# A change to a kernel

A Trainium2 kernel in raw Bass. Each change is traced through the code before it is run; then its result is given, and at the end why.

## The inputs

The reference program's inputs, by name, type and shape:

~~~text
dense_ctx: float32 [512, 16]
ids: int32 [512, 39]
tbl_0: float32 [125000, 16]
tbl_1: float32 [125000, 16]
tbl_2: float32 [1250, 16]
tbl_3: float32 [1250, 16]
tbl_4: float32 [12500, 16]
tbl_5: float32 [1000, 16]
tbl_6: float32 [1250, 16]
tbl_7: float32 [125000, 16]
tbl_8: float32 [1000, 16]
tbl_9: float32 [1000, 16]
tbl_10: float32 [1000, 16]
tbl_11: float32 [1250, 16]
tbl_12: float32 [1250, 16]
tbl_13: float32 [1250, 16]
tbl_14: float32 [1250, 16]
tbl_15: float32 [1250, 16]
tbl_16: float32 [12500, 16]
tbl_17: float32 [1000, 16]
tbl_18: float32 [12500, 16]
tbl_19: float32 [1000, 16]
tbl_20: float32 [1250, 16]
tbl_21: float32 [125000, 16]
tbl_22: float32 [125000, 16]
tbl_23: float32 [125000, 16]
tbl_24: float32 [1250, 16]
tbl_25: float32 [125000, 16]
tbl_26: float32 [125000, 16]
tbl_27: float32 [1000, 16]
tbl_28: float32 [125000, 16]
tbl_29: float32 [12500, 16]
tbl_30: float32 [12500, 16]
tbl_31: float32 [1000, 16]
tbl_32: float32 [1250, 16]
tbl_33: float32 [12500, 16]
tbl_34: float32 [12500, 16]
tbl_35: float32 [125000, 16]
tbl_36: float32 [1250, 16]
tbl_37: float32 [125000, 16]
tbl_38: float32 [1250, 16]
W_top1: float32 [400, 512]
b_top1: float32 [512]
W_top2: float32 [512, 256]
b_top2: float32 [256]
W_top3: float32 [256, 1]
L0_rec_W0: float32 [128, 1521]
L0_rec_b0: float32 [128]
L0_rec_W1: float32 [128, 4992]
L0_rec_b1: float32 [128]
L0_rec_W2: float32 [128, 4992]
L0_rec_b2: float32 [128]
~~~

## The kernel

This version passes the check below.

~~~python
from contextlib import ExitStack
import concourse.bass as bass
from concourse import mybir
F32 = mybir.dt.float32
F32R = mybir.dt.float32r
I32 = mybir.dt.int32
ALU = mybir.AluOpType
ACT = mybir.ActivationFunctionType
AX = mybir.AxisListType
P = 128
BATCH, FIELDS, DIM, HID = 512, 39, 16, 128
CTX = 16
TOP1, TOP2 = 512, 256
TILE_B = P // DIM
TILES = 4
GROUP_B = TILE_B * TILES
GROUP_N = P * TILES
GROUPS = BATCH // GROUP_B
NT = GROUPS * TILES
QUARTERS = P // GROUP_B
PER_Q = -(-FIELDS // QUARTERS)
SHORT_Q = FIELDS - PER_Q * (QUARTERS - 1)
COLS = QUARTERS * PER_Q
REPS, CHUNKS = 3, 7
ROWS = REPS * FIELDS
LAST_ROWS = 2 * FIELDS
HALF = (FIELDS - 1) // 2
BANK_F = 4
BANKS = -(-FIELDS // BANK_F)
LAST_F = FIELDS - BANK_F * (BANKS - 1)
RING = 5
GRAM = FIELDS + 1
ACT_SCALES = (1, 2, 4, 5, 7, 8, 9)
DVE_SCALES = (0, 3, 6)
POOL_SUMS = ((1, 2), (4,), (7,))
DVE_SUMS = (5, 8)
TWICE = (1, 2, 4)
N_ACT, N_DVE = len(ACT_SCALES), len(DVE_SCALES)
N_POOL_SUM, N_CHAIN, N_TAIL = len(POOL_SUMS), len(DVE_SUMS), 6
SUMS_AT = {0: (("last chain", 1),), 3: (("tail", 0),), 5: (("tail", 1),), 6: (("tail", 2),), 7: (("chain", 0), ("tail", 3)), 8: (("tail", 4),), 9: (("tail", 5),)}
GRAM_AT = 3
PAIR_SLOTS = ((0, 6), (0, 9), (1, 2), (1, 5), (1, 8), (2, 1), (2, 4))
LAYER0_SLOTS = ((1, 2), (1, 5), (1, 8), (2, 1), (2, 4), (2, 7), (2, 9))
HIGH_SLOT = (3, 1)
LOW_SLOT = (3, 3)
Z0_SLOT = (3, 4)
DIMS_SLOT = (0, 3)
THREE_SLOT = (1, 9)
TURN_SLOT = (3, 3)
COPY_SLOT = (3, 4)
WARM = 24
DIMS_TURN = 7
EARLY = 3
PLAIN = 8
SPLIT_RING = 4
def fields_of(m):
    return BANK_F if m < BANKS - 1 else LAST_F
def tower(nc, dense_ctx, ids, table, bases, W_top1, b_top1, W_top2, b_top2, W_top3,
          W0, b0, W1, b1, W2, b2, out):
    ctx = ExitStack()
    with ctx:
        def sb(name, shape, dt=F32):
            return ctx.enter_context(nc.sbuf_tensor(name, shape, dt))
        def pb(name):
            return ctx.enter_context(nc.psum_tensor(name, [P, 512], F32))
        def sem(name):
            return ctx.enter_context(nc.semaphore(name))
        ident = sb("ident", [P, P])
        mask = sb("mask", [P, TILE_B])
        ids_all = sb("ids_all", [P, GROUPS, PER_Q], I32)
        one = sb("one", [P, 1])
        base = sb("base", [P, PER_Q], I32)
        idx = [sb(f"idx{u}", [P, PER_Q], I32) for u in range(2)]
        emb = [sb(f"emb{u}", [P, PER_Q, DIM]) for u in range(2)]
        embq = [sb(f"embq{u}", [P, DIM, PER_Q]) for u in range(2)]
        embt = sb("embt", [2 * GROUP_B, DIM, COLS])
        x0t = [sb(f"x0t{u}", [P, TILES, COLS]) for u in range(2)]
        x0a = sb("x0a", [P, TILES, COLS])
        x0t3 = sb("x0t3", [P, TILES, ROWS])
        x0r = sb("x0r", [ROWS, GROUP_N])
        late = sb("late", [P, CHUNKS * GROUP_N])
        x1h = [sb(f"x1h{u}", [P, GROUP_N], F32R) for u in range(2)]
        x1l = [sb(f"x1l{u}", [P, GROUP_N], F32R) for u in range(2)]
        w0t = sb("w0t", [ROWS, CHUNKS, HID])
        w1h = sb("w1h", [P, FIELDS * HID], F32R)
        w1l = sb("w1l", [P, FIELDS * HID], F32R)
        w2t = sb("w2t", [P, FIELDS, HID])
        prod = {m: [sb(f"prod{m}_{u}", [P, BANK_F * HID]) for u in range(2 if m in TWICE else 1)]
                for m in ACT_SCALES}
        acc_d = [sb(f"acc_d{u}", [P, BANK_F * HID]) for u in range(2)]
        acc_p = [sb(f"acc_p{u}", [P, BANK_F * HID]) for u in range(2)]
        x2h = [sb(f"x2h{u}", [P, HID], F32R) for u in range(2)]
        x2l = [sb(f"x2l{u}", [P, HID], F32R) for u in range(2)]
        x0h = sb("x0h", [P, TILES, COLS], F32R)
        x0l = sb("x0l", [P, TILES, COLS])
        bdiag_h = [sb(f"bdiag_h{u}", [P, TILE_B, GRAM], F32R) for u in range(2)]
        bdiag_l = [sb(f"bdiag_l{u}", [P, TILE_B, GRAM], F32R) for u in range(2)]
        gram = sb("gram", [P, GRAM, BATCH])
        z0raw = sb("z0raw", [P, BATCH])
        b0c = sb("b0c", [P, 1])
        b2c = sb("b2c", [P, 1])
        b0s = sb("b0s", [P, 1])
        b2s = sb("b2s", [P, 1])
        wt3 = sb("wt3", [P, TOP2 // P])
        bt1 = sb("bt1", [P, TOP1 // P])
        bt2 = sb("bt2", [P, TOP2 // P])
        dctx = sb("dctx", [P, BATCH // P, CTX])
        yrow = x0r[0:1, :]
        flat = gram[:, :, :].rearrange("p c b -> p (c b)")
        w1raw = flat[:, 0:FIELDS * HID]
        w2raw = flat[:, 5120:5120 + FIELDS * HID]
        w0raw = flat[:, 10240:10240 + FIELDS * FIELDS]
        w0sym = flat[:, 12288:12288 + CHUNKS * ROWS]
        pairs = late[0:ROWS, :].rearrange("p (c n) -> p c n", c=CHUNKS)
        wt1 = late[:, 0:3 * TOP1].rearrange("p (c n) -> p c n", c=3)
        wt2 = late[:, 3 * TOP1:3 * TOP1 + TOP1 // P * TOP2].rearrange("p (c n) -> p c n", n=TOP2)
        wt1c = late[0:CTX, 5 * GROUP_N:6 * GROUP_N]
        dctxt = late[0:CTX, 6 * GROUP_N:7 * GROUP_N]
        spare = [b for m in ACT_SCALES for b in prod[m]]
        z0s, z2s = spare[0:2]
        h1 = spare[2:2 + TOP1 // P]
        h2 = spare[2 + TOP1 // P:2 + TOP1 // P + TOP2 // P]
        w2h, w2l = w1h, w1l
        gram_h = [b[:, :] for b in x1h] + [w1h[:, i * BATCH:(i + 1) * BATCH] for i in range(SPLIT_RING - 2)]
        gram_l = [b[:, :] for b in x1l] + [w1l[:, i * BATCH:(i + 1) * BATCH] for i in range(SPLIT_RING - 2)]
        x0d = nc.dram_tensor("x0_scratch", [2, 2 * FIELDS, GROUP_N], F32, kind="Internal").ap()
        yb = [pb(f"yb{i}") for i in range(RING)]
        p0 = pb("p0")
        pt = pb("pt")
        pg = pb("pg")
        ids_in = sem("ids_in")
        idx_ready = sem("idx_ready")
        gathered = [sem(f"gathered{u}") for u in range(2)]
        embq_ready = sem("embq_ready")
        embt_in = sem("embt_in")
        w0_in = sem("w0_in")
        w1_in = sem("w1_in")
        w2_in = [sem(f"w2_in{h}") for h in range(2)]
        small_in = sem("small_in")
        b1_in = sem("b1_in")
        dense_in = sem("dense_in")
        consts = sem("consts")
        w0_sym = sem("w0_sym")
        w_turned = sem("w_turned")
        w_hi = sem("w_hi")
        w_lo = sem("w_lo")
        sp_waited = sem("sp_waited")
        x0a_in = sem("x0a_in")
        x0t_in = [sem(f"x0t_in{u}") for u in range(2)]
        x0t3_ready = sem("x0t3_ready")
        x0_turned = sem("x0_turned")
        x0r_ready = sem("x0r_ready")
        x0d_out = sem("x0d_out")
        rolled_in = [sem(f"rolled_in{h}") for h in range(2)]
        pairs_ready = sem("pairs_ready")
        l0_done = sem("l0_done")
        x1h_ready = sem("x1h_ready")
        x1l_ready = sem("x1l_ready")
        z0_ready = sem("z0_ready")
        bank_ready = sem("bank_ready")
        act_scaled = sem("act_scaled")
        dve_scaled = sem("dve_scaled")
        pool_summed = sem("pool_summed")
        chain_summed = sem("chain_summed")
        tail_summed = sem("tail_summed")
        x0_split = sem("x0_split")
        bdiag_ready = sem("bdiag_ready")
        gram_done = sem("gram_done")
        gram_copied = sem("gram_copied")
        w2_high = sem("w2_high")
        w2_low = sem("w2_low")
        gram_high = sem("gram_high")
        gram_low = sem("gram_low")
        gram_used = sem("gram_used")
        z2_done = sem("z2_done")
        z_ready = sem("z_ready")
        ctx_turned = sem("ctx_turned")
        bias_ready = sem("bias_ready")
        h1_done = sem("h1_done")
        h1_ready = sem("h1_ready")
        h2_done = sem("h2_done")
        h2_ready = sem("h2_ready")
        y_done = sem("y_done")
        y_ready = sem("y_ready")
        y_out = sem("y_out")
        def wait_scaled(eng, T, m):
            if m in ACT_SCALES:
                eng.wait_ge(act_scaled, T * N_ACT + ACT_SCALES.index(m) + 1)
            else:
                eng.wait_ge(dve_scaled, T * N_DVE + DVE_SCALES.index(m) + 1)
        def wait_product_free(eng, T, m):
            back = 2 if m in TWICE else 1
            if not at_least(T, back):
                return
            T = T - back
            for k, ms in enumerate(POOL_SUMS):
                if m in ms:
                    eng.wait_ge(pool_summed, T * N_POOL_SUM + k + 1)
            if m in DVE_SUMS:
                eng.wait_ge(chain_summed, T * N_CHAIN + DVE_SUMS.index(m) + 1)
            if m == BANKS - 1:
                eng.wait_ge(tail_summed, T * N_TAIL + 1)
        def product(m, t):
            return prod[m][t % len(prod[m])]
        def at_least(T, n):
            return not isinstance(T, int) or T >= n
        W_BANKS = -(-FIELDS // 4)
        W0_BANKS = -(-CHUNKS // 4)
        TURNS = W0_BANKS + 2 * W_BANKS
        W2_HALF = W_BANKS // 2
        W2_CUT = W2_HALF * 4 * HID
        def split_weights(b):
            j = PLAIN + 4 * b
            return j * HID, min(j + 4, FIELDS) * HID
        W2_SPLITS = -(-(FIELDS - PLAIN) // 4)
        w2flat = w2t[:, :, :].rearrange("p j h -> p (j h)")
        block = ctx.enter_context(nc.Block())
        @block.sync
        def _(sp):
            sp.dma_start(base[:, :], bases).then_inc(ids_in, 16)
            sp.dma_start(ids_all[:, :, :], ids).then_inc(ids_in, 16)
            sp.dma_start(w0raw, W0).then_inc(w0_in, 16)
            sp.dma_start(w1raw, W1).then_inc(w1_in, 16)
            sp.dma_start(dctx[:, :, :], dense_ctx.rearrange("(c p) n -> p c n", p=P)).then_inc(small_in, 16)
            with nc.allow_non_contiguous_dma(reason="a few bias columns"):
                sp.dma_start(wt3[:, :], W_top3.rearrange("(c p) n -> p (c n)", p=P)).then_inc(small_in, 16)
                sp.dma_start(bt1[:, :], b_top1.rearrange("(c p) -> p c", p=P)).then_inc(small_in, 16)
                sp.dma_start(bt2[:, :], b_top2.rearrange("(c p) -> p c", p=P)).then_inc(small_in, 16)
            def samples(g, u):
                for h in range(QUARTERS):
                    sp.dma_start(embt[u * GROUP_B:(u + 1) * GROUP_B, :, h * PER_Q:(h + 1) * PER_Q],
                                 embq[u][h * GROUP_B:(h + 1) * GROUP_B, :, :]).then_inc(embt_in, 16)
            def columns(dst, g, u, done):
                for t in range(TILES):
                    b = u * GROUP_B + t * TILE_B
                    sp.dma_start(dst[:, t, :], embt[b:b + TILE_B, :, :]).then_inc(done, 16)
            def store_fields(g, u):
                sp.wait_ge(x0r_ready, g + 1)
                sp.dma_start(x0d[u, :, :], x0r[0:2 * FIELDS, :]).then_inc(x0d_out, 16)
            def load_rolled(g, u):
                sp.wait_ge(x0d_out, (g + 1) * 16)
                for h, (c0, c1) in enumerate(((0, EARLY), (EARLY, CHUNKS))):
                    for q in range(REPS):
                        n = c1 - c0 - (1 if q == REPS - 1 and c1 == CHUNKS else 0)
                        first = x0d[u, c0 + CHUNKS * q:c0 + CHUNKS * q + FIELDS, :]
                        row = first.ap[0][0]
                        src = bass.AP(first.tensor, first.offset, [[row, FIELDS], [row, n], [1, GROUP_N]])
                        sp.dma_start(pairs[q * FIELDS:(q + 1) * FIELDS, c0:c0 + n, :], src).then_inc(rolled_in[h], 16)
            def early_columns(g, u):
                if at_least(g, 1):
                    sp.wait_ge(x0t3_ready, g)
                    sp.sem_inc(sp_waited, 1)
                sp.wait_ge(embt_in, (g + 1) * (16 * QUARTERS))
                columns(x0a, g, u, x0a_in)
            def prepare(g, u):
                sp.wait_ge(embq_ready, g + 1)
                samples(g, u)
                early_columns(g, u)
                store_fields(g, u)
                load_rolled(g, u)
            def period(g, u, more=2):
                if more > 0:
                    if at_least(g, 1):
                        sp.wait_ge(act_scaled, g * (TILES * N_ACT))
                        sp.sem_inc(sp_waited, 1)
                        sp.wait_ge(dve_scaled, g * (TILES * N_DVE))
                        sp.wait_ge(bdiag_ready, g * (TILES * N_DVE))
                    columns(x0t[1 - u], g + 1, 1 - u, x0t_in[1 - u])
                if more > 1:
                    prepare(g + 2, u)
            def load_w2(h):
                w = slice(h * W2_CUT, (h + 1) * W2_CUT if h == 0 else FIELDS * HID)
                sp.dma_start(w2raw[:, w], W2[:, w]).then_inc(w2_in[h], 16)
            sp.wait_ge(embq_ready, 1)
            samples(0, 0)
            load_w2(0)
            early_columns(0, 0)
            load_w2(1)
            store_fields(0, 0)
            sp.wait_ge(embq_ready, 2)
            samples(1, 1)
            load_rolled(0, 0)
            columns(x0t[0], 0, 0, x0t_in[0])
            early_columns(1, 1)
            store_fields(1, 1)
            load_rolled(1, 1)
            period(0, 0)
            period(1, 1)
            with sp.Fori(1, GROUPS // 2 - 1) as it:
                period(it * 2, 0)
                period(it * 2 + 1, 1)
            period(GROUPS - 2, 0, 1)
            sp.wait_ge(l0_done, GROUPS)
            sp.dma_start(wt1, W_top1[0:3 * P, :].rearrange("(c p) n -> p c n", p=P)).then_inc(dense_in, 16)
            sp.dma_start(wt1c, W_top1[3 * P:3 * P + CTX, :]).then_inc(dense_in, 16)
            sp.dma_start(wt2, W_top2.rearrange("(c p) n -> p c n", p=P)).then_inc(dense_in, 16)
            sp.wait_ge(y_ready, 1)
            sp.dma_start(out.rearrange("b n -> n b"), yrow).then_inc(y_out, 16)
            sp.wait_ge(y_out, 16)
        @block.gpsimd
        def _(pool):
            def rows_of(g, u):
                pool.tensor_tensor(idx[u][:, 0:SHORT_Q], ids_all[:, g, 0:SHORT_Q] if isinstance(g, int) else
                                   ids_all[:, bass.ds(g, 1), 0:SHORT_Q].rearrange("p g i -> p (g i)"),
                                   base[:, 0:SHORT_Q], ALU.add).then_inc(idx_ready, 1)
                n = (QUARTERS - 1) * GROUP_B
                pool.tensor_tensor(idx[u][0:n, SHORT_Q:PER_Q], ids_all[0:n, g, SHORT_Q:PER_Q] if isinstance(g, int) else
                                   ids_all[0:n, bass.ds(g, 1), SHORT_Q:PER_Q].rearrange("p g i -> p (g i)"),
                                   base[0:n, SHORT_Q:PER_Q], ALU.add).then_inc(idx_ready, 1)
            def gather(u, i):
                n = P if i < SHORT_Q else (QUARTERS - 1) * GROUP_B
                pool.indirect_dma_start(emb[u][0:n, i, :], None, table[:, :],
                                        bass.IndirectOffsetOnAxis(idx[u][0:n, i:i + 1], 0)).then_inc(gathered[u], 16)
            pool.memset(ident[:, :], 1.0).then_inc(consts, 1)
            pool.memset(mask[:, :], 1.0).then_inc(consts, 1)
            pool.memset(one[:, :], 1.0).then_inc(consts, 1)
            pool.wait_ge(consts, 1)
            pool.affine_select(out=ident[:, :], in_=ident[:, :], compare_op=ALU.is_equal, fill=0.0,
                               base=0, pattern=[[-1, P]], channel_multiplier=1).then_inc(consts, 1)
            pool.wait_ge(consts, 4)
            pool.affine_select(out=mask[:, :], in_=mask[:, :], compare_op=ALU.is_ge, fill=0.0,
                               base=0, pattern=[[-DIM, TILE_B]], channel_multiplier=1).then_inc(consts, 1)
            pool.wait_ge(consts, 5)
            pool.affine_select(out=mask[:, :], in_=mask[:, :], compare_op=ALU.is_ge, fill=0.0,
                               base=DIM - 1, pattern=[[DIM, TILE_B]], channel_multiplier=-1).then_inc(consts, 1)
            pool.wait_ge(consts, 6)
            for u in range(2):
                pool.tensor_copy(bdiag_h[u][:, :, FIELDS], mask[:, :]).then_inc(consts, 1)
                pool.tensor_tensor(bdiag_l[u][:, :, FIELDS], mask[:, :], mask[:, :], ALU.subtract).then_inc(consts, 1)
            for u in range(2):
                pool.memset(emb[u][:, :, :], 0.0).then_inc(consts, 1)
            pool.wait_ge(consts, 12)
            pool.wait_ge(ids_in, 16 * 2)
            for u in range(2):
                rows_of(u, u)
                pool.wait_ge(idx_ready, 2 * (u + 1))
                for i in range(PER_Q):
                    gather(u, i)
            pool.wait_ge(embq_ready, 1)
            rows_of(2, 0)
            pool.wait_ge(idx_ready, 2 * 3)
            for i in range(PER_Q):
                gather(0, i)
            def tile(g, t, u):
                T = g * TILES + t
                if at_least(T, 2):
                    pool.wait_ge(gram_done, T - 1)
                for part, dst in ((x0h[:, :, :].bitcast(F32), bdiag_h), (x0l, bdiag_l)):
                    op = pool.tensor_tensor(dst[t % 2][:, :, 0:FIELDS],
                                            mask[:, :, None].to_broadcast([P, TILE_B, FIELDS]),
                                            part[:, t, None, 0:FIELDS].to_broadcast([P, TILE_B, FIELDS]),
                                            ALU.mult)
                op.then_inc(bdiag_ready, N_DVE)
            def sums(g, t, k):
                T = g * TILES + t
                acc = acc_p[t % 2]
                for m in POOL_SUMS[k]:
                    wait_scaled(pool, T, m)
                if k == 0:
                    if at_least(T, 2):
                        pool.wait_ge(tail_summed, (T - 2) * N_TAIL + 2)
                    a, b = (product(m, t)[:, :] for m in POOL_SUMS[0])
                    pool.tensor_tensor(acc[:, :], a, b, ALU.add).then_inc(pool_summed, 1)
                else:
                    pool.wait_ge(pool_summed, T * N_POOL_SUM + k)
                    pool.tensor_tensor(acc[:, :], acc[:, :], product(POOL_SUMS[k][0], t)[:, :],
                                       ALU.add).then_inc(pool_summed, 1)
            def period(g, u, more):
                todo = list(range(PER_Q)) if more else []
                if more:
                    pool.wait_ge(embq_ready, g + 2)
                pool.wait_ge(x0t_in[u], (g + 2 - u) * (8 * TILES))
                if at_least(g, 1):
                    pool.wait_ge(bdiag_ready, g * (TILES * N_DVE))
                pool.tensor_tensor(x0h[:, :, :], x0t[u][:, :, :], one[:, :, None].to_broadcast([P, TILES, COLS]),
                                   ALU.mult).then_inc(x0_split, 1)
                pool.wait_ge(x0_split, 2 * g + 1)
                pool.tensor_tensor(x0l[:, :, :], x0t[u][:, :, :], x0h[:, :, :].bitcast(F32),
                                   ALU.subtract).then_inc(x0_split, 1)
                pool.wait_ge(x0_split, 2 * g + 2)
                for t in range(TILES):
                    tile(g, t, u)
                    if more and t == 0:
                        rows_of(g + 3, 1 - u)
                        pool.wait_ge(idx_ready, 2 * (g + 4))
                    for s in range(N_POOL_SUM):
                        sums(g, t, s)
                        if todo:
                            gather(1 - u, todo.pop(0))
            period(0, 0, True)
            with pool.Fori(0, GROUPS // 2 - 2) as it:
                period(it * 2 + 1, 1, True)
                period(it * 2 + 2, 0, True)
            period(GROUPS - 3, 1, False)
            period(GROUPS - 2, 0, False)
            period(GROUPS - 1, 1, False)
            for b in range(W2_SPLITS):
                lo, hi = split_weights(b)
                pool.wait_ge(w2_high, b + 1)
                pool.tensor_tensor(w2l[:, lo:hi], w2flat[:, lo:hi], w2h[:, lo:hi].bitcast(F32),
                                   ALU.subtract).then_inc(w2_low, 1)
        @block.scalar
        def _(act):
            act.wait_ge(ids_in, 16 * 2)
            with nc.allow_non_contiguous_dma(reason="a few bias columns"):
                act.dma_start(b0c[:, :], b0.rearrange("(p n) -> p n", n=1)).then_inc(small_in, 16)
                act.dma_start(b2c[:, :], b2.rearrange("(p n) -> p n", n=1)).then_inc(small_in, 16)
            act.dma_start(product(BANKS - 1, 0)[:, LAST_F * HID:BANK_F * HID],
                          b1.rearrange("(a h) -> a h", a=1).to_broadcast([P, HID])).then_inc(b1_in, 16)
            def copy_weights(n):
                act.wait_ge(w_turned, n + 1)
                if n < W0_BANKS:
                    for i in range(4 * n, min(4 * n + 4, CHUNKS)):
                        rows = ROWS if i < CHUNKS - 1 else LAST_ROWS
                        op = act.activation(w0t[0:rows, i, :], yb[n % RING][0:rows, (i % 4) * HID:(i % 4 + 1) * HID], ACT.Copy)
                    op.then_inc(w_hi, 1)
                else:
                    j = 4 * (n - W0_BANKS)
                    w = min(4, FIELDS - j) * HID
                    act.activation(w1h[:, j * HID:j * HID + w], yb[n % RING][:, 0:w], ACT.Copy).then_inc(w_hi, 1)
            def copy_fields(g):
                act.wait_ge(x0_turned, g + 1)
                if at_least(g, 1):
                    act.wait_ge(pairs_ready, g * CHUNKS)
                act.activation(x0r[:, :], pt[0:ROWS, :], ACT.Copy).then_inc(x0r_ready, 1)
            def dims_outside(g, half_g, u):
                act.wait_ge(gathered[u], (half_g + 1) * (16 * PER_Q))
                if at_least(g, 2):
                    act.wait_ge(embt_in, (g - 1) * (16 * QUARTERS))
                act.activation(embq[u][:, :, :], emb[u][:, :, :].rearrange("p i d -> p d i"),
                               ACT.Copy).then_inc(embq_ready, 1)
            def three_times(g):
                act.wait_ge(x0a_in, (g + 1) * (16 * TILES))
                if at_least(g, 1):
                    act.wait_ge(x0_turned, g)
                act.activation(x0t3[:, :, :].rearrange("p t (r j) -> p t r j", r=REPS),
                               x0a[:, :, None, 0:FIELDS].to_broadcast([P, TILES, REPS, FIELDS]),
                               ACT.Copy).then_inc(x0t3_ready, 1)
            def high_part(g, u):
                act.wait_ge(l0_done, g + 1)
                if at_least(g, 2):
                    act.wait_ge(bank_ready, (g - 1) * (TILES * BANKS))
                act.activation(x1h[u][:, :], p0[:, :], ACT.Identity, bias=b0c[:, :]).then_inc(x1h_ready, 1)
            def copy_gram(T):
                act.wait_ge(gram_done, T + 1)
                act.activation(gram[:, :, bass.ds(T * TILE_B, TILE_B)],
                               pg[:, 0:TILE_B * GRAM].rearrange("p (b c) -> p c b", c=GRAM),
                               ACT.Copy).then_inc(gram_copied, 1)
            def scale(g, t, u, m):
                T = g * TILES + t
                if t == 0 and m == ACT_SCALES[0]:
                    act.wait_ge(x0t_in[u], (g + 2 - u) * (8 * TILES))
                act.wait_ge(bank_ready, T * BANKS + m + 1)
                wait_product_free(act, T, m)
                for i in range(fields_of(m)):
                    j = BANK_F * m + i
                    op = act.activation(product(m, t)[:, i * HID:(i + 1) * HID], yb[m % RING][:, i * HID:(i + 1) * HID],
                                        ACT.Copy, scale=x0t[u][:, t, j:j + 1])
                op.then_inc(act_scaled, 1)
            def period(g, half_g, u, more):
                for t in range(TILES):
                    T = g * TILES + t
                    for m in range(BANKS):
                        if m in ACT_SCALES:
                            scale(g, t, u, m)
                        if more > 0 and (t, m) == HIGH_SLOT:
                            high_part(g + 1, 1 - u)
                        if more > 1 and (t, m) == DIMS_SLOT:
                            dims_outside(g + 2, half_g + 1, u)
                        if more > 1 and (t, m) == THREE_SLOT:
                            three_times(g + 2)
                        if more > 1 and (t, m) == COPY_SLOT:
                            copy_fields(g + 2)
                        if m == GRAM_AT and at_least(T, 2):
                            copy_gram(T - 2)
            for n in range(W0_BANKS):
                copy_weights(n)
            for n in range(W0_BANKS, W0_BANKS + W_BANKS):
                if n == DIMS_TURN:
                    dims_outside(0, 0, 0)
                copy_weights(n)
            three_times(0)
            dims_outside(1, 0, 1)
            copy_fields(0)
            act.wait_ge(small_in, 16 * 6)
            act.activation(b0s[:, :], b0c[:, :], ACT.Copy, scale=float(DIM)).then_inc(bias_ready, 1)
            act.activation(b2s[:, :], b2c[:, :], ACT.Copy, scale=float(DIM)).then_inc(bias_ready, 1)
            three_times(1)
            high_part(0, 0)
            copy_fields(1)
            period(0, 0, 0, 2)
            period(1, 0, 1, 2)
            with act.Fori(1, GROUPS // 2 - 1) as it:
                period(it * 2, it, 0, 2)
                period(it * 2 + 1, it, 1, 2)
            period(GROUPS - 2, GROUPS // 2 - 1, 0, 1)
            period(GROUPS - 1, GROUPS // 2 - 1, 1, 0)
            def w2_high_part(b):
                lo, hi = split_weights(b)
                if b == 0:
                    act.wait_ge(bank_ready, NT * BANKS)
                act.activation(w2h[:, lo:hi], w2flat[:, lo:hi], ACT.Copy).then_inc(w2_high, 1)
            def gram_high_part(i):
                r = i % SPLIT_RING
                if i == 0:
                    act.wait_ge(gram_copied, NT)
                if i >= SPLIT_RING:
                    act.wait_ge(gram_used, i - SPLIT_RING + 1)
                act.activation(gram_h[r], gram[:, PLAIN + i, :], ACT.Copy).then_inc(gram_high, 1)
            copy_gram(NT - 2)
            for b in range(W2_SPLITS // 2):
                w2_high_part(b)
            copy_gram(NT - 1)
            for i in range(FIELDS - PLAIN):
                gram_high_part(i)
                if 1 <= i <= W2_SPLITS - W2_SPLITS // 2:
                    w2_high_part(W2_SPLITS // 2 + i - 1)
                if i == 2 * SPLIT_RING:
                    act.wait_ge(ctx_turned, 1)
                    act.activation(dctxt, pt[0:CTX, :], ACT.Copy).then_inc(z_ready, 1)
                    act.wait_ge(z0_ready, GROUPS)
                    act.wait_ge(pool_summed, NT * N_POOL_SUM)
                    act.wait_ge(tail_summed, NT * N_TAIL)
                    act.activation(z0s[:, :], z0raw[:, :], ACT.Identity, bias=b0s[:, :]).then_inc(z_ready, 1)
            act.wait_ge(z2_done, 1)
            act.activation(z2s[:, :], p0[:, :], ACT.Identity, bias=b2s[:, :]).then_inc(z_ready, 1)
            for c in range(TOP1 // P):
                act.wait_ge(h1_done, c + 1)
                act.activation(h1[c][:, :], yb[c][:, :], ACT.Relu, bias=bt1[:, c:c + 1]).then_inc(h1_ready, 1)
            for c in range(TOP2 // P):
                act.wait_ge(h2_done, c + 1)
                act.activation(h2[c][:, :], (pt, pg)[c][:, :], ACT.Relu, bias=bt2[:, c:c + 1]).then_inc(h2_ready, 1)
            act.wait_ge(y_done, 1)
            act.activation(yrow, p0[0:1, :], ACT.Copy).then_inc(y_ready, 1)
        @block.vector
        def _(dve):
            dve.wait_ge(w0_in, 16)
            step = FIELDS + 1
            def cut(at, n):
                return w0raw[:, at:at + step * (n - 1) + 1:step]
            for s in range(HALF + 1):
                at = (s % CHUNKS) * ROWS + (s // CHUNKS) * FIELDS
                n = FIELDS - s
                if s == 0:
                    dve.tensor_copy(w0sym[:, at:at + FIELDS], cut(0, FIELDS)).then_inc(w0_sym, 1)
                else:
                    dve.tensor_tensor(w0sym[:, at:at + n], cut(s, n), cut(FIELDS * s, n), ALU.add).then_inc(w0_sym, 1)
                    dve.tensor_tensor(w0sym[:, at + n:at + FIELDS], cut(step * n + s - FIELDS, s),
                                      cut(step * n + FIELDS * (s - FIELDS), s), ALU.add).then_inc(w0_sym, 1)
            def low_weights(n):
                k = n - W0_BANKS
                j = 4 * (k % W_BANKS)
                w = min(4, FIELDS - j) * HID
                dve.wait_ge(w_turned, n + 1)
                if k < W_BANKS:
                    dve.wait_ge(w_hi, n + 1)
                    dve.tensor_tensor(w1l[:, j * HID:j * HID + w], yb[n % RING][:, 0:w],
                                      w1h[:, j * HID:j * HID + w].bitcast(F32), ALU.subtract).then_inc(w_lo, 1)
                else:
                    dve.tensor_copy(w2t[:, j:j + w // HID, :].rearrange("p j h -> p (j h)"),
                                    yb[n % RING][:, 0:w]).then_inc(w_lo, 1)
            def pair_chunk(g, c):
                rows = ROWS if c < CHUNKS - 1 else LAST_ROWS
                if c == 0:
                    dve.wait_ge(x0r_ready, g + 1)
                if c in (0, EARLY):
                    dve.wait_ge(rolled_in[c // EARLY], (g + 1) * (16 * REPS))
                dve.tensor_tensor(pairs[0:rows, c, :], pairs[0:rows, c, :], x0r[0:rows, :],
                                  ALU.mult).then_inc(pairs_ready, 1)
            def low_part(g, u):
                dve.wait_ge(x1h_ready, g + 1)
                dve.scalar_tensor_tensor(out=x1l[u][:, :], in0=p0[:, :], scalar=b0c[:, :],
                                         in1=x1h[u][:, :].bitcast(F32), op0=ALU.add,
                                         op1=ALU.subtract).then_inc(x1l_ready, 1)
            def sum_dims(g):
                dve.wait_ge(l0_done, g + 1)
                dve.tensor_reduce(z0raw[:, bass.ds(g * GROUP_B, GROUP_B)],
                                  p0[:, :].rearrange("p (b d) -> p b d", d=DIM), AX.X,
                                  ALU.add).then_inc(z0_ready, 1)
            def scale(g, t, u, m):
                T = g * TILES + t
                n = fields_of(m)
                if t == 0 and m == DVE_SCALES[0]:
                    dve.wait_ge(x0t_in[u], (g + 2 - u) * (8 * TILES))
                dve.wait_ge(bank_ready, T * BANKS + m + 1)
                acc = acc_d[t % 2]
                if m == DVE_SCALES[0]:
                    if at_least(T, 2):
                        dve.wait_ge(tail_summed, (T - 1) * N_TAIL)
                    dve.tensor_tensor(acc[:, :].rearrange("p (j h) -> p j h", h=HID),
                                      yb[m % RING][:, :].rearrange("p (j h) -> p j h", h=HID),
                                      x0t[u][:, t, BANK_F * m:BANK_F * (m + 1), None].to_broadcast([P, BANK_F, HID]),
                                      ALU.mult).then_inc(dve_scaled, 1)
                    return
                dve.wait_ge(dve_scaled, T * N_DVE + DVE_SCALES.index(m))
                for i in range(BANK_F):
                    j = BANK_F * m + i
                    part = acc[:, i * HID:(i + 1) * HID]
                    op = dve.scalar_tensor_tensor(out=part, in0=yb[m % RING][:, i * HID:(i + 1) * HID],
                                                  scalar=x0t[u][:, t, j:j + 1], in1=part,
                                                  op0=ALU.mult, op1=ALU.add)
                op.then_inc(dve_scaled, 1)
            def chain_sum(T, p, k):
                m = DVE_SUMS[k]
                if k == 0:
                    dve.wait_ge(dve_scaled, (T + 1) * N_DVE)
                else:
                    dve.wait_ge(chain_summed, T * N_CHAIN + k)
                wait_scaled(dve, T, m)
                dve.tensor_tensor(acc_d[p][:, :], acc_d[p][:, :], product(m, p)[:, :],
                                  ALU.add).then_inc(chain_summed, 1)
            def tail_sum(T, p, k):
                acc = acc_d[p]
                if k == 0:
                    dve.wait_ge(chain_summed, (T + 1) * N_CHAIN)
                    wait_scaled(dve, T, BANKS - 1)
                    dve.tensor_tensor(acc[:, :], acc[:, :], product(BANKS - 1, p)[:, :], ALU.add).then_inc(tail_summed, 1)
                    return
                dve.wait_ge(tail_summed, T * N_TAIL + k)
                if k == 1:
                    dve.wait_ge(pool_summed, (T + 1) * N_POOL_SUM)
                    dve.tensor_tensor(acc[:, :], acc[:, :], acc_p[p][:, :], ALU.add).then_inc(tail_summed, 1)
                elif k == 2:
                    dve.tensor_tensor(acc[:, 0:2 * HID], acc[:, 0:2 * HID], acc[:, 2 * HID:4 * HID],
                                      ALU.add).then_inc(tail_summed, 1)
                elif k == 3:
                    if at_least(T, 2):
                        dve.wait_ge(gram_done, T - 1)
                    dve.tensor_tensor(x2h[p][:, :], acc[:, 0:HID], acc[:, HID:2 * HID],
                                      ALU.add).then_inc(tail_summed, 1)
                elif k == 4:
                    dve.tensor_tensor(acc[:, 0:HID], acc[:, 0:HID], acc[:, HID:2 * HID],
                                      ALU.add).then_inc(tail_summed, 1)
                else:
                    dve.tensor_tensor(x2l[p][:, :], acc[:, 0:HID], x2h[p][:, :].bitcast(F32),
                                      ALU.subtract).then_inc(tail_summed, 1)
            def period(g, u, more):
                for t in range(TILES):
                    T = g * TILES + t
                    for m in range(BANKS):
                        if m in DVE_SCALES:
                            scale(g, t, u, m)
                        for kind, k in SUMS_AT.get(m, ()):
                            if kind == "chain":
                                chain_sum(T, t % 2, k)
                            elif at_least(T, 1):
                                (tail_sum if kind == "tail" else chain_sum)(T - 1, (t + 1) % 2, k)
                        if more and (t, m) in PAIR_SLOTS:
                            pair_chunk(g + 1, PAIR_SLOTS.index((t, m)))
                        if more and (t, m) == LOW_SLOT:
                            low_part(g + 1, 1 - u)
                        if more and (t, m) == Z0_SLOT:
                            sum_dims(g + 1)
            for n in range(W0_BANKS, TURNS):
                low_weights(n)
            for c in range(CHUNKS):
                pair_chunk(0, c)
            low_part(0, 0)
            sum_dims(0)
            dve.wait_ge(b1_in, 16)
            period(0, 0, True)
            period(1, 1, True)
            with dve.Fori(1, GROUPS // 2 - 1) as it:
                period(it * 2, 0, True)
                period(it * 2 + 1, 1, True)
            period(GROUPS - 2, 0, True)
            period(GROUPS - 1, 1, False)
            chain_sum(NT - 1, (NT - 1) % 2, N_CHAIN - 1)
            for k in range(N_TAIL):
                tail_sum(NT - 1, (NT - 1) % 2, k)
            for i in range(FIELDS - PLAIN):
                r = i % SPLIT_RING
                if i >= SPLIT_RING:
                    dve.wait_ge(gram_used, i - SPLIT_RING + 1)
                dve.wait_ge(gram_high, i + 1)
                dve.tensor_tensor(gram_l[r], gram[:, PLAIN + i, :], gram_h[r].bitcast(F32),
                                  ALU.subtract).then_inc(gram_low, 1)
        @block.tensor
        def _(pe):
            pe.wait_ge(consts, 10)
            pe.wait_ge(w0_sym, 2 * HALF + 1)
            def wait_bank(n):
                if n < W0_BANKS + RING:
                    if n >= RING:
                        pe.wait_ge(w_hi, n - RING + 1)
                else:
                    pe.wait_ge(w_lo, n - RING - W0_BANKS + 1)
            def turn_weights(n):
                if n >= RING:
                    wait_bank(n)
                if n == W0_BANKS:
                    pe.wait_ge(w1_in, 16)
                for h in range(2):
                    if n == W0_BANKS + W_BANKS + h * W2_HALF:
                        pe.wait_ge(w2_in[h], 16)
                if n < W0_BANKS:
                    for i in range(4 * n, min(4 * n + 4, CHUNKS)):
                        rows = ROWS if i < CHUNKS - 1 else LAST_ROWS
                        op = pe.transpose(yb[n % RING][0:rows, (i % 4) * HID:(i % 4 + 1) * HID],
                                          w0sym[:, i * ROWS:i * ROWS + rows], ident[:, :])
                else:
                    raw = w1raw if n < W0_BANKS + W_BANKS else w2raw
                    j0 = 4 * ((n - W0_BANKS) % W_BANKS)
                    for j in range(j0, min(j0 + 4, FIELDS)):
                        op = pe.transpose(yb[n % RING][:, (j - j0) * HID:(j - j0 + 1) * HID],
                                          raw[:, j * HID:(j + 1) * HID], ident[:, :])
                op.then_inc(w_turned, 1)
            def turn_fields(g):
                pe.wait_ge(x0t3_ready, g + 1)
                if at_least(g, 1):
                    pe.wait_ge(x0r_ready, g)
                for t in range(TILES):
                    op = pe.transpose(pt[0:ROWS, t * P:(t + 1) * P], x0t3[:, t, :], ident[:, :])
                op.then_inc(x0_turned, 1)
            def layer0(g, c):
                if c == 0 and at_least(g, 1):
                    pe.wait_ge(x1h_ready, g)
                    pe.wait_ge(x1l_ready, g)
                    pe.wait_ge(z0_ready, g)
                rows = ROWS if c < CHUNKS - 1 else LAST_ROWS
                pe.wait_ge(pairs_ready, g * CHUNKS + c + 1)
                op = pe.matmul(p0[:, :], w0t[0:rows, c, :], pairs[0:rows, c, :],
                               start=(c == 0), stop=(c == CHUNKS - 1))
                if c == CHUNKS - 1:
                    op.then_inc(l0_done, 1)
            def gram_product(T, p):
                pe.wait_ge(tail_summed, (T + 1) * N_TAIL)
                pe.wait_ge(bdiag_ready, (T + 1) * N_DVE)
                if at_least(T, 1):
                    pe.wait_ge(gram_copied, T)
                high, low = (b[p][:, :, :].rearrange("p b c -> p (b c)") for b in (bdiag_h, bdiag_l))
                pe.matmul(pg[:, 0:TILE_B * GRAM], x2h[p][:, :], high, start=True, stop=False)
                pe.matmul(pg[:, 0:TILE_B * GRAM], x2h[p][:, :], low, start=False, stop=False)
                pe.matmul(pg[:, 0:TILE_B * GRAM], x2l[p][:, :], high, start=False, stop=True).then_inc(gram_done, 1)
            def layer1_bank(g, t, u, m):
                T = g * TILES + t
                if m >= RING:
                    wait_scaled(pe, T, m - RING)
                elif at_least(T, 1):
                    wait_scaled(pe, T - 1, m + BANKS - RING)
                w = fields_of(m) * HID
                at = BANK_F * m * HID
                cols = slice(t * P, (t + 1) * P)
                hi, lo = x1h[u][:, cols], x1l[u][:, cols]
                pe.matmul(yb[m % RING][:, 0:w], hi, w1h[:, at:at + w], start=True, stop=False)
                pe.matmul(yb[m % RING][:, 0:w], hi, w1l[:, at:at + w], start=False, stop=False)
                pe.matmul(yb[m % RING][:, 0:w], lo, w1h[:, at:at + w], start=False,
                          stop=True).then_inc(bank_ready, 1)
            def period(g, u, more):
                pe.wait_ge(x1h_ready, g + 1)
                pe.wait_ge(x1l_ready, g + 1)
                for t in range(TILES):
                    T = g * TILES + t
                    for m in range(BANKS):
                        layer1_bank(g, t, u, m)
                        if m == GRAM_AT and at_least(T, 2):
                            gram_product(T - 2, t % 2)
                        if (t, m) == TURN_SLOT and more > 1:
                            turn_fields(g + 2)
                        if (t, m) in LAYER0_SLOTS and more > 0:
                            layer0(g + 1, LAYER0_SLOTS.index((t, m)))
            for n in range(W0_BANKS + W_BANKS):
                turn_weights(n)
            turn_fields(0)
            for n in range(W0_BANKS + W_BANKS, TURNS):
                turn_weights(n)
            for i in range(WARM):
                pe.transpose(p0[:, 0:P], ident[:, :], ident[:, :])
            pe.wait_ge(w_hi, W0_BANKS)
            for c in range(CHUNKS):
                layer0(0, c)
            turn_fields(1)
            pe.wait_ge(w_hi, W0_BANKS + W_BANKS)
            pe.wait_ge(w_lo, 2 * W_BANKS)
            period(0, 0, 2)
            period(1, 1, 2)
            with pe.Fori(1, GROUPS // 2 - 1) as it:
                period(it * 2, 0, 2)
                period(it * 2 + 1, 1, 2)
            period(GROUPS - 2, 0, 1)
            period(GROUPS - 1, 1, 0)
            pe.wait_ge(small_in, 16 * 6)
            pe.wait_ge(x0r_ready, GROUPS)
            for c in range(BATCH // P):
                op = pe.transpose(pt[0:CTX, c * P:(c + 1) * P], dctx[:, c, :], ident[:, :])
            op.then_inc(ctx_turned, 1)
            gram_product(NT - 2, 0)
            def layer2_plain(h):
                cols = slice(h * BATCH // 2, (h + 1) * BATCH // 2)
                for j in range(PLAIN):
                    pe.matmul(p0[:, cols], w2t[:, j, :], gram[:, j, cols], start=(h == 0 and j == 0), stop=False)
            pe.wait_ge(gram_copied, NT // 2)
            layer2_plain(0)
            gram_product(NT - 1, 1)
            pe.wait_ge(gram_copied, NT)
            layer2_plain(1)
            for i in range(FIELDS - PLAIN):
                r, j = i % SPLIT_RING, PLAIN + i
                w = slice(j * HID, (j + 1) * HID)
                pe.wait_ge(w2_high, i // 4 + 1)
                pe.wait_ge(gram_high, i + 1)
                pe.matmul(p0[:, :], w2h[:, w], gram_h[r], start=False, stop=False)
                pe.wait_ge(w2_low, i // 4 + 1)
                pe.matmul(p0[:, :], w2l[:, w], gram_h[r], start=False, stop=False)
                pe.wait_ge(gram_low, i + 1)
                op = pe.matmul(p0[:, :], w2h[:, w], gram_l[r], start=False, stop=(j == FIELDS - 1))
                op.then_inc(z2_done if j == FIELDS - 1 else gram_used, 1)
            pe.wait_ge(z_ready, 2)
            pe.wait_ge(dense_in, 16 * 3)
            for c in range(TOP1 // P):
                wait_scaled(pe, NT - 1, BANKS - RING + c)
                cols = slice(c * P, (c + 1) * P)
                pe.matmul(yb[c][:, :], wt1[:, 0, cols], z0s[:, :], start=True, stop=False)
                pe.matmul(yb[c][:, :], wt1[:, 1, cols], gram[:, FIELDS, :], start=False, stop=False)
                pe.matmul(yb[c][:, :], wt1c[:, cols], dctxt, start=False, stop=False)
            pe.wait_ge(z_ready, 3)
            for c in range(TOP1 // P):
                pe.matmul(yb[c][:, :], wt1[:, 2, c * P:(c + 1) * P], z2s[:, :], start=False,
                          stop=True).then_inc(h1_done, 1)
            for c in range(TOP1 // P):
                pe.wait_ge(h1_ready, c + 1)
                for o in range(TOP2 // P):
                    op = pe.matmul((pt, pg)[o][:, :], wt2[:, c, o * P:(o + 1) * P], h1[c][:, :],
                                   start=(c == 0), stop=(c == TOP1 // P - 1))
                    if c == TOP1 // P - 1:
                        op.then_inc(h2_done, 1)
            for c in range(TOP2 // P):
                pe.wait_ge(h2_ready, c + 1)
                op = pe.matmul(p0[0:1, :], wt3[:, c:c + 1], h2[c][:, :], start=(c == 0), stop=(c == TOP2 // P - 1))
            op.then_inc(y_done, 1)
_REST = ["W_top1", "b_top1", "W_top2", "b_top2", "W_top3", "L0_rec_W0", "L0_rec_b0",
         "L0_rec_W1", "L0_rec_b1", "L0_rec_W2", "L0_rec_b2"]
def kernel(**inputs):
    import numpy as _np
    import concourse.bacc as _bacc
    from concourse import mybir as _mybir
    from concourse.bass_utils import run_bass_kernel_spmd as _run
    nc = _bacc.Bacc("TRN2", target_bir_lowering=False, num_devices=1,
                     dynamic_dma_scratch_size=8192)
    arrays, aps = {}, {}
    tables = [_np.asarray(inputs[f"tbl_{j}"]) for j in range(FIELDS)]
    begins = [0]
    for t in tables[:-1]:
        begins.append(begins[-1] + t.shape[0])
    begins += [0] * (COLS - FIELDS)
    laid = {"table": _np.concatenate(tables, axis=0),
            "bases": _np.repeat(_np.array(begins, _np.int32).reshape(QUARTERS, PER_Q), GROUP_B, axis=0)}
    given = _np.asarray(inputs["ids"])
    ids = _np.zeros((BATCH, COLS), given.dtype)
    ids[:, :FIELDS] = given
    laid["ids"] = ids.reshape(GROUPS, GROUP_B, QUARTERS, PER_Q).transpose(2, 1, 0, 3).reshape(P, GROUPS, PER_Q)
    for name in ["dense_ctx", "ids", "table", "bases"] + _REST:
        a = _np.ascontiguousarray(laid[name] if name in laid else inputs[name])
        arrays[f"in_{name}_dram"] = a
        aps[name] = nc.dram_tensor(f"in_{name}_dram", a.shape, _mybir.dt.from_np(a.dtype),
                                   kind="ExternalInput").ap()
    out = nc.dram_tensor("out_0_dram", (BATCH, 1), _mybir.dt.float32, kind="ExternalOutput").ap()
    tower(nc, aps["dense_ctx"], aps["ids"], aps["table"], aps["bases"], *[aps[n] for n in _REST], out)
    r = _run(nc, [arrays], core_ids=[0])
    return r.results[0]["out_0_dram"]
~~~

## The check

Each version is built for the chip and then run in the instruction-level simulator with its race detector on. The run must end, and the outputs must be finite and agree with the reference within bounds. A version can fail by a data race, a semaphore race, a deadlock, NaN or inf, wrong values, a read of memory that it has not written, or a refusal by the build. The simulator fills memory that was never written with NaN and refuses most reads of bytes that still belong to an earlier tile. The race detector takes semaphore waits and drains, with what follows from them, as order. Queue order serves between TensorE's matmuls and transposes, except in the row-tile case below; on another engine it does not order a compute instruction's write after an earlier compute instruction's read, whatever the distance. It also counts as data races, when nothing orders them, two engines on one PSUM bank and 32-partition quadrant, reads included; two matmuls from different row tiles of one tiling mode into one bank and quadrant; and two Pool instructions in which different Q7 cores both read or both write the same 16 partitions, the cores being counted from each operand's start partition. A wait on an engine's compute instruction covers its earlier compute instructions. Most reads of SBUF or PSUM bytes last written under another tensor's name are refused, padding included.

## Change 1, to the kernel above

~~~diff
--- before.py
+++ after.py
@@ -37,13 +37,19 @@
 TWICE = (1, 2, 4)
 N_ACT, N_DVE = len(ACT_SCALES), len(DVE_SCALES)
 N_POOL_SUM, N_CHAIN, N_TAIL = len(POOL_SUMS), len(DVE_SUMS), 6
-SUMS_AT = {0: (("last chain", 1),), 3: (("tail", 0),), 5: (("tail", 1),), 6: (("tail", 2),), 7: (("chain", 0), ("tail", 3)), 8: (("tail", 4),), 9: (("tail", 5),)}
+SUMS_AT = {0: (("last chain", 1),),
+           3: (("tail", 0),),
+           5: (("tail", 1),),
+           6: (("tail", 2),),
+           7: (("chain", 0), ("tail", 3)),
+           8: (("tail", 4),),
+           9: (("tail", 5),)}
 GRAM_AT = 3
-PAIR_SLOTS = ((0, 6), (0, 9), (1, 2), (1, 5), (1, 8), (2, 1), (2, 4))
-LAYER0_SLOTS = ((1, 2), (1, 5), (1, 8), (2, 1), (2, 4), (2, 7), (2, 9))
-HIGH_SLOT = (3, 1)
-LOW_SLOT = (3, 3)
-Z0_SLOT = (3, 4)
+PAIR_SLOTS = ((0, 6), (0, 9), (1, 3), (1, 6), (1, 9), (2, 3), (2, 6))
+LAYER0_SLOTS = ((1, 3), (1, 6), (1, 9), (2, 2), (2, 5), (2, 8), (3, 1))
+HIGH_SLOT = (3, 2)
+LOW_SLOT = (3, 4)
+Z0_SLOT = (3, 9)
 DIMS_SLOT = (0, 3)
 THREE_SLOT = (1, 9)
 TURN_SLOT = (3, 3)
~~~

### Trace

1. The diff, hunk by hunk.
   - `SUMS_AT` is spread over several lines. Key by key (0, 3, 5, 6, 7, 8, 9) the tuples are the same.
   - `PAIR_SLOTS`: chunks 2 to 6 move from (1,2),(1,5),(1,8),(2,1),(2,4) to (1,3),(1,6),(1,9),(2,3),(2,6). VectorE, `pairs`, `x0r`, `pairs_ready`, `rolled_in`.
   - `LAYER0_SLOTS`: all seven move later, the last from (2,9) to (3,1). TensorE, `p0`, `pairs`, `l0_done`.
   - `HIGH_SLOT` (3,1) to (3,2): ScalarE, `p0`, `x1h`. `LOW_SLOT` (3,3) to (3,4): VectorE, `p0`, `x1l`. `Z0_SLOT` (3,4) to (3,9): VectorE, `p0`, `z0raw`.

2. Is every slot reached exactly once? `BANKS = -(-39 // 4)` = 10, so m runs 0 to 9, and t runs 0 to 3. The slot tests on all three engines stand in the m loop, outside `if m in ACT_SCALES` and `if m in DVE_SCALES`, so (3,4) on VectorE and (1,9) are visited. Each tuple has seven distinct pairs in ascending order, so `.index` gives 0 to 6 in issue order and `start=(c == 0)` still comes first.

3. Can TensorE and VectorE wait on each other over `pairs_ready`? `layer0(g+1, c)` waits for (g+1)*7+c+1. Producer slot against consumer slot, by c:
   - c0: (0,6) to (1,3); c1: (0,9) to (1,6); c2: (1,3) to (1,9); c3: (1,6) to (2,2).
   - c4: (1,9) to (2,5); c5: (2,3) to (2,8); c6: (2,6) to (3,1).

   VectorE at (2,6) needs `bank_ready` for bank (2,6), and TensorE has issued that before (3,1). The tightest is c6: TensorE's bank (3,1) already waits, through `wait_scaled(pe, T - 1, m + BANKS - RING)`, for m = 6 of tile 2, whose scale stands just before the tail sum and chunk 6 on VectorE. Tail sum 2 there waits only for tail sum 1, which at m = 5 waited for Pool's sums of the previous tile. Those need only that tile's scales. No cycle.

4. The other waits on `p0` readiness. ScalarE at (3,2) finishes scale 2, then `high_part(g+1)` waits `l0_done` ≥ g+2, raised by TensorE at (3,1), which needs nothing from ScalarE at or beyond (3,2). `wait_scaled` at bank (3,1) concerns tile 2. VectorE's `low_part` at (3,4) waits `x1h_ready` from (3,2); ScalarE's scale 2 there needs bank (3,2), which TensorE issues after waiting for scale (2,7). VectorE's `scale` for (3,3) was issued before, so TensorE is not starved. `sum_dims` at (3,9) waits for an `l0_done` already reached. TensorE's next period waits `x1h_ready` and `x1l_ready` at g+2, both raised by slot (3,4). All are met.

5. Does the later z0 slot let TensorE overwrite `p0` early? `layer0` with c = 0 holds `pe.wait_ge(z0_ready, g)` in its own numbering: for group g+1 it needs g+1 increments, so group g's sum, now made at (3,9) of period g-1, must be complete. The consumer is at (1,3) of period g, and VectorE reaches (0,6) of that period only after (3,9) of the previous one. The order is explicit and no deadlock arises.

6. Could ScalarE and VectorE read bank `p0` at once, which the Trainium skill's PSUM page counts as a collision even for two reads? `high_part` reads at (3,2); `low_part` starts with `dve.wait_ge(x1h_ready, g + 1)`. `sum_dims` waits only on `l0_done`, but on VectorE's queue it is behind `low_part`, (3,9) after (3,4), so the wait on `x1h_ready` has already been passed. The next ScalarE read is of the next group, behind `l0_done`, whose first matmul waited on `z0_ready`. The bank is never shared.

7. Does the reload of `pairs` still come after its last matmul, now at (3,1) instead of (2,9)? `load_rolled(g+2)` waits `x0d_out` ≥ (g+3)*16. That store waited `x0r_ready` ≥ g+3, made by `copy_fields(g+2)`, which waited `x0_turned` ≥ g+3, made by `turn_fields(g+2)` at `TURN_SLOT` = (3,3) on TensorE. Issue order there: `layer0(g+1, 6)` at (3,1), banks (3,2) and (3,3), gram, then the transposes. The Trainium skill's TensorE page states that matmuls complete in program order, and the increment sits on the last transpose, so `x0_turned` covers the chunk 6 read. Two banks of margin remain. For g = 0: load for group 2 follows `layer0(1,6)`; a middle g = 6 is alike; at g = GROUPS-2 = 62 no reload exists, and the `late` overwrite by dense weights waits `l0_done` ≥ GROUPS.

8. Does `x0r` survive until the later chunk 6? `copy_fields(g+2)` at ScalarE (3,4) waits `pairs_ready` ≥ (g+2)*7, which is precisely the end of group g+1. VectorE raises that at (2,6) and needs nothing from ScalarE past tile 2 or so, so the wait is finite and the overwrite ordered. The same chain keeps `rolled_in` of group g+2 behind VectorE's waits for group g+1, so no different increment can meet them.

9. Are the x1 buffers free? `high_part(g+1)` writes `x1h[1-u]` after `bank_ready` ≥ g*40, meaning every bank of group g-1, the previous user of that buffer. `low_part` inherits this through `x1h_ready`. With the slots later, the guard counts are unchanged.

10. Shared slots. TensorE at (1,3) now does bank 3, `gram_product(T-2)`, then `layer0` chunk 0. The gram wait is `tail_summed` ≥ (T-1)*6, finished by VectorE at (0,9), which has no wait on (1,3). The gram writes `pg` and layer0 writes `p0`, separate banks. VectorE at (1,9) and (3,9) does tail 5 first, then chunk 4 or z0; those touch `acc_d`, `x2l`, `pairs`, `z0raw`, disjoint buffers.

11. The end of the run. The last `sum_dims` (group 63) is at (3,9) of period 62. `layer2_plain(0)` later overwrites `p0`; before it `gram_product(NT - 2, 0)` waits `tail_summed` ≥ (NT-1)*6, a VectorE instruction of period 63, which covers that read. ScalarE's `z0s` waits `z0_ready` ≥ GROUPS. Prologue calls use no slots.

12. Weighing. No operand, shape or wait count changed; only issue positions moved, and each moved access keeps an explicit guard or an engine order that stands. The riskiest access is likely the `pairs` read by chunk 6 at (3,1), which step 7 protects against the reload by its preceding the transposes; `(t, m) == TURN_SLOT` with (3,3) still closes it. The forecast is a pass.

Verdict before the run: it passes the check (chance of passing: 95 in 100).

### Result

The version passed the check.

## Why change 1 passed

A near version failed with a data race:

~~~text
PsumBankConflict: PSUM bank conflict (core 0): DVE READ(p0) and the earlier Activation READ(p0) both use PSUM bank 5, partitions 0-31, and nothing orders them: the earlier instruction is Activation instruction #122 and engine DVE is only synchronized with Activation instructions through #117.
Prior Instruction I-1289 : ACT Activation wait:S[l0_done]>=2 out=[dt.float32r@x1h1_set:[[512, 128], [1, 512]]] in=[dt.float32@p0_set:[[512, 128], [1, 512]], dt.float32@b0c_set:[[1, 128], [1, 1]], 1, 0] func=ActivationFunctionType.Identity  update:S[x1h_ready]++1
[cut]
~~~

From that version to this one:

~~~diff
--- before.py
+++ after.py
@@ -38,11 +38,17 @@
 N_ACT, N_DVE = len(ACT_SCALES), len(DVE_SCALES)
 N_POOL_SUM, N_CHAIN, N_TAIL = len(POOL_SUMS), len(DVE_SUMS), 6
-SUMS_AT = {0: (("last chain", 1),), 3: (("tail", 0),), 5: (("tail", 1),), 6: (("tail", 2),), 7: (("chain", 0), ("tail", 3)), 8: (("tail", 4),), 9: (("tail", 5),)}
+SUMS_AT = {0: (("last chain", 1),),
+           3: (("tail", 0),),
+           5: (("tail", 1),),
+           6: (("tail", 2),),
+           7: (("chain", 0), ("tail", 3)),
+           8: (("tail", 4),),
+           9: (("tail", 5),)}
 GRAM_AT = 3
 PAIR_SLOTS = ((0, 6), (0, 9), (1, 3), (1, 6), (1, 9), (2, 3), (2, 6))
 LAYER0_SLOTS = ((1, 3), (1, 6), (1, 9), (2, 2), (2, 5), (2, 8), (3, 1))
 HIGH_SLOT = (3, 2)
-LOW_SLOT = (3, 8)
-Z0_SLOT = (3, 6)
+LOW_SLOT = (3, 4)
+Z0_SLOT = (3, 9)
 DIMS_SLOT = (0, 3)
 THREE_SLOT = (1, 9)
~~~

The place most easily broken is bank `p0`, which both ScalarE and VectorE read for one group. `high_part` reads it at (3,2) and raises `x1h_ready`; `low_part` waits `dve.wait_ge(x1h_ready, g + 1)`. `sum_dims` waits only `dve.wait_ge(l0_done, g + 1)`, which says nothing about the ScalarE read. In the passing version `LOW_SLOT = (3, 4)` stands before `Z0_SLOT = (3, 9)`, so on VectorE's own queue the `x1h_ready` wait is met before `sum_dims` issues.

The near version had `LOW_SLOT = (3, 8)` and `Z0_SLOT = (3, 6)`. There `sum_dims` ran first, with `l0_done` alone. The message shows that: a DVE read of `p0` against the Activation `p0` read that waits `l0_done` >= 2 and updates `x1h_ready`, "nothing orders them". The DVE instruction is not printed, but VectorE reads `p0` only in `low_part` and `sum_dims`, and `low_part` waits on `x1h_ready`, so it is `sum_dims(1)`.

The deciding rule is that two engines reading one PSUM bank and quadrant need an order. The message applies it, and the Trainium skill's PSUM page says such reads collide on the chip too. The original slots, `LOW_SLOT = (3, 3)` and `Z0_SLOT = (3, 4)`, gave the same protection.

The trace in hindsight. The forecast was right. Step 6 decided it: it named the read-against-read collision, saw that `sum_dims` waits only on `l0_done`, and closed it by "(3,9) after (3,4)". The near run shows that the slot order matters with `sum_dims` at (3,6). At (3,9) a second order exists that step 6 does not mention: `chain_sum` at (3,7) has waited on `act_scaled` for bank 5 of that tile, which ScalarE scales after `high_part`.

Step 12 ranks the chunk 6 read of `pairs` as riskiest; the near failure lay at step 6's place instead.

Step 8 holds: VectorE at (2,6) depends on no ScalarE instruction of tile 3. Step 3's slot table and step 7's waits recount correctly. Step 3 is wrong that c6 alone is the tightest, since c5, (2,3) to (2,8), has the same five banks, and that Pool's sums need only that tile's scales, since the first one also waits for `tail_summed` of two tiles before. Steps 7 and 11 miscount the groups: `GROUPS` is 512 // 32 = 16, so `GROUPS - 2` is 14, the last `sum_dims` is for group 15 in period 14, and the tail sum that guards it stands in period 15; 62 and 63 are tile numbers. The conclusions of these steps still hold. The pass settles, for the simulator, the doubts on `pairs` reload and on deadlock.

To carry over. When slots of a software-pipelined kernel move, check for each PSUM bank read by two engines whether one reader's order rests only on following another instruction's semaphore wait in its own queue, and whether the new slots keep that order.
